# Filler order and weight-split timing in the last self-attention turn, where the kernel hands over to cross-attention

A Trainium2 kernel in raw Bass, reviewed for correctness before it was run.

## The reference

~~~python
import numpy as np
import jax
import jax.numpy as jnp
def _softmax(x, axis=-1):
    return jax.nn.softmax(x, axis=axis)
def _gelu(x):
    return jax.nn.gelu(x, approximate=True)
def _silu(x):
    return jax.nn.silu(x)
def _sigmoid(x):
    return jax.nn.sigmoid(x)
def _layernorm(x, axis=-1, eps=1e-05):
    m = jnp.mean(x, axis=axis, keepdims=True)
    v = jnp.var(x, axis=axis, keepdims=True)
    return (x - m) / jnp.sqrt(v + eps)
def _scatter_add(tgt, idx, src, axis=0):
    return tgt.at[idx].add(src)
def _segment_sum(src, seg, n):
    return jax.ops.segment_sum(src, seg, n)
kernel_name = 'mk_decoder_postln_d1_seqx_r4_9bbc1a'
def setup_inputs(seed: int=0):
    np.random.seed(seed)
    _w = jnp.asarray
    def _rec_inputs():
        import jax
        import jax.numpy as jnp
        _rk = jax.random.key(seed)
        x = 7.22e-05 + 1 * jax.random.normal(jax.random.fold_in(_rk, 1), (8, 256, 512), jnp.float32)
        _lenS = 256 - jax.random.randint(jax.random.fold_in(_rk, 7), (8,), 0, max(1, 256 // 4) + 1, jnp.int32)
        _lenS2 = 256 - jax.random.randint(jax.random.fold_in(_rk, 8), (8,), 0, max(1, 256 // 4) + 1, jnp.int32)
        _ctx_512P = jax.random.normal(jax.random.fold_in(_rk, 11), (8, 16, 128), jnp.float32)
        _ctx_512c = jax.random.dirichlet(jax.random.fold_in(_rk, 511), 0.3 * jnp.ones((16,), jnp.float32), (8, 256))
        _ctx_512t = jnp.einsum('bsk,bkd->bsd', _ctx_512c, _ctx_512P)
        _ctx_512t = _ctx_512t * jax.lax.rsqrt(jnp.mean(jnp.square(_ctx_512t)) + 1e-12) * 0.953939
        ctx_512 = -0.000514642 + 1.00011 * (_ctx_512t + 0.3 * jax.random.normal(jax.random.fold_in(_rk, 611), (8, 256, 128), jnp.float32))
        return (x, ctx_512)
    x, ctx_512 = _rec_inputs()
    def _L0_attn_setup():
        import math
        import jax, jax.numpy as jnp
        import numpy as np
        N_EMBD = 512
        N_HEAD = 16
        N_KV_HEAD = 4
        HEAD_DIM = N_EMBD // N_HEAD
        GROUP = N_HEAD // N_KV_HEAD
        key = jax.random.key(seed)
        ks = jax.random.split(key, 6)
        B, T = (2, 512)
        s = 1.0 / math.sqrt(N_EMBD)
        x = jax.random.normal(ks[0], (B, T, N_EMBD), dtype=jnp.float32)
        Wq = jax.random.normal(ks[1], (N_EMBD, N_HEAD * HEAD_DIM), dtype=jnp.float32) * s
        Wk = jax.random.normal(ks[2], (N_EMBD, N_KV_HEAD * HEAD_DIM), dtype=jnp.float32) * s
        Wv = jax.random.normal(ks[3], (N_EMBD, N_KV_HEAD * HEAD_DIM), dtype=jnp.float32) * s
        Wo = jax.random.normal(ks[4], (N_EMBD, N_EMBD), dtype=jnp.float32) * s
        return {'x': x, 'Wq': Wq, 'Wk': Wk, 'Wv': Wv, 'Wo': Wo}
    _L0_attn_all = _L0_attn_setup()
    _L0_attn_in = {k: v for k, v in _L0_attn_all.items() if k in ('Wq', 'Wk', 'Wv', 'Wo')}
    del _L0_attn_all
    def _L0_xattn_setup():
        import jax, jax.numpy as jnp
        import numpy as np
        B, S, H, NH, L = (2, 512, 512, 16, 128)
        HD = H // NH
        key = jax.random.key(seed)
        k1, k2, k3, k4, k5 = jax.random.split(key, 5)
        scale = 0.02
        return {'q': jax.random.normal(k1, (B, S, H), dtype=jnp.float32), 'latent_kv': jax.random.normal(k2, (B, S, L), dtype=jnp.float32), 'Wq': jax.random.normal(k3, (H, H), dtype=jnp.float32) * scale, 'Wkv_expand': jax.random.normal(k4, (2 * H, L), dtype=jnp.float32) * scale, 'Wout': jax.random.normal(k5, (H, H), dtype=jnp.float32) * scale}
    _L0_xattn_all = _L0_xattn_setup()
    _L0_xattn_in = {k: v for k, v in _L0_xattn_all.items() if k in ('Wq', 'Wkv_expand', 'Wout')}
    del _L0_xattn_all
    def _L0_ffn_setup():
        import jax, jax.numpy as jnp
        import numpy as np
        import math
        B, S, D = (2, 512, 512)
        P = 4
        PW = 2
        L = 2
        STD = 0.02
        EPS = 1e-05
        def _layer_norm(x, g, b):
            m = jnp.mean(x, axis=-1, keepdims=True)
            v = jnp.mean(jnp.square(x - m), axis=-1, keepdims=True)
            return (x - m) * jax.lax.rsqrt(v + EPS) * g + b
        key = jax.random.key(seed)
        ks = jax.random.split(key, 16)
        n = lambda k, shape: jax.random.normal(k, shape, dtype=jnp.float32) * STD
        inp = {'x': jax.random.normal(ks[0], (B, S, D), dtype=jnp.float32), 'amp_w': n(ks[1], (D, D)), 'amp_b': jnp.zeros((D,), jnp.float32), 'ph_w': n(ks[2], (D, D)), 'ph_b': jnp.zeros((D,), jnp.float32), 'ent_w': n(ks[3], (L, D, P * D)), 'ent_b': jnp.zeros((L, P * D), jnp.float32), 'ent_pw': n(ks[4], (L, P * D, D)), 'ent_pb': jnp.zeros((L, D), jnp.float32), 'path_w': n(ks[5], (L, PW, D, D)), 'path_b': jnp.zeros((L, PW, D), jnp.float32), 'phase': jax.random.normal(ks[6], (L, PW, D), dtype=jnp.float32), 'ln3_g': jnp.ones((L, D), jnp.float32), 'ln3_b': jnp.zeros((L, D), jnp.float32), 'ln4_g': jnp.ones((L, D), jnp.float32), 'ln4_b': jnp.zeros((L, D), jnp.float32)}
        return inp
    _L0_ffn_all = _L0_ffn_setup()
    _L0_ffn_in = {k: v for k, v in _L0_ffn_all.items() if k in ('amp_w', 'amp_b', 'ph_w', 'ph_b', 'ent_w', 'ent_b', 'ent_pw', 'ent_pb', 'path_w', 'path_b', 'phase', 'ln3_g', 'ln3_b', 'ln4_g', 'ln4_b')}
    del _L0_ffn_all
    return {'x': x, 'ctx_512': ctx_512, 'L0_attn_Wq': _L0_attn_in['Wq'], 'L0_attn_Wk': _L0_attn_in['Wk'], 'L0_attn_Wv': _L0_attn_in['Wv'], 'L0_attn_Wo': _L0_attn_in['Wo'], 'L0_xattn_Wq': _L0_xattn_in['Wq'], 'L0_xattn_Wkv_expand': _L0_xattn_in['Wkv_expand'], 'L0_xattn_Wout': _L0_xattn_in['Wout'], 'L0_ffn_amp_w': _L0_ffn_in['amp_w'], 'L0_ffn_amp_b': _L0_ffn_in['amp_b'], 'L0_ffn_ph_w': _L0_ffn_in['ph_w'], 'L0_ffn_ph_b': _L0_ffn_in['ph_b'], 'L0_ffn_ent_w': _L0_ffn_in['ent_w'], 'L0_ffn_ent_b': _L0_ffn_in['ent_b'], 'L0_ffn_ent_pw': _L0_ffn_in['ent_pw'], 'L0_ffn_ent_pb': _L0_ffn_in['ent_pb'], 'L0_ffn_path_w': _L0_ffn_in['path_w'], 'L0_ffn_path_b': _L0_ffn_in['path_b'], 'L0_ffn_phase': _L0_ffn_in['phase'], 'L0_ffn_ln3_g': _L0_ffn_in['ln3_g'], 'L0_ffn_ln3_b': _L0_ffn_in['ln3_b'], 'L0_ffn_ln4_g': _L0_ffn_in['ln4_g'], 'L0_ffn_ln4_b': _L0_ffn_in['ln4_b']}
def reference(x, ctx_512, L0_attn_Wq, L0_attn_Wk, L0_attn_Wv, L0_attn_Wo, L0_xattn_Wq, L0_xattn_Wkv_expand, L0_xattn_Wout, L0_ffn_amp_w, L0_ffn_amp_b, L0_ffn_ph_w, L0_ffn_ph_b, L0_ffn_ent_w, L0_ffn_ent_b, L0_ffn_ent_pw, L0_ffn_ent_pb, L0_ffn_path_w, L0_ffn_path_b, L0_ffn_phase, L0_ffn_ln3_g, L0_ffn_ln3_b, L0_ffn_ln4_g, L0_ffn_ln4_b):
    import jax
    import jax.numpy as jnp
    def _L0_attn_ref(x, Wq, Wk, Wv, Wo):
        import math
        import jax, jax.numpy as jnp
        import numpy as np
        N_EMBD = 512
        N_HEAD = 16
        N_KV_HEAD = 4
        HEAD_DIM = N_EMBD // N_HEAD
        GROUP = N_HEAD // N_KV_HEAD
        B, T, _ = x.shape
        q = (x @ Wq).reshape(B, T, N_HEAD, HEAD_DIM).transpose(0, 2, 1, 3)
        k = (x @ Wk).reshape(B, T, N_KV_HEAD, HEAD_DIM).transpose(0, 2, 1, 3)
        v = (x @ Wv).reshape(B, T, N_KV_HEAD, HEAD_DIM).transpose(0, 2, 1, 3)
        k = jnp.repeat(k, GROUP, axis=1)
        v = jnp.repeat(v, GROUP, axis=1)
        scale = 1.0 / math.sqrt(HEAD_DIM)
        att = jnp.einsum('bhqd,bhkd->bhqk', q, k) * scale
        causal = jnp.tril(jnp.ones((T, T), dtype=bool))
        att = jnp.where(causal[None, None], att, -jnp.inf)
        att = jax.nn.softmax(att, axis=-1)
        y = jnp.einsum('bhqk,bhkd->bhqd', att, v)
        y = y.transpose(0, 2, 1, 3).reshape(B, T, N_EMBD)
        return y @ Wo
    def _L0_xattn_ref(q, latent_kv, Wq, Wkv_expand, Wout):
        import jax, jax.numpy as jnp
        import numpy as np
        B, S, H, NH, L = (2, 512, 512, 16, 128)
        HD = H // NH
        b, sq, _ = q.shape
        sk = latent_kv.shape[1]
        qp = q @ Wq.T
        kv = latent_kv @ Wkv_expand.T
        k, v = jnp.split(kv, 2, axis=-1)
        qh = qp.reshape(b, sq, NH, HD).transpose(0, 2, 1, 3)
        kh = k.reshape(b, sk, NH, HD).transpose(0, 2, 1, 3)
        vh = v.reshape(b, sk, NH, HD).transpose(0, 2, 1, 3)
        inv_sqrt_d = 1.0 / jnp.sqrt(jnp.float32(HD))
        scores = jnp.einsum('bhqd,bhkd->bhqk', qh, kh) * inv_sqrt_d
        causal = jnp.tril(jnp.ones((sq, sk), dtype=bool))
        scores = jnp.where(causal, scores, jnp.finfo(scores.dtype).min)
        attn = jax.nn.softmax(scores, axis=-1)
        out = jnp.einsum('bhqk,bhkd->bhqd', attn, vh)
        out = out.transpose(0, 2, 1, 3).reshape(b, sq, H)
        return out @ Wout.T
    def _L0_ffn_ref(x, amp_w, amp_b, ph_w, ph_b, ent_w, ent_b, ent_pw, ent_pb, path_w, path_b, phase, ln3_g, ln3_b, ln4_g, ln4_b):
        import jax, jax.numpy as jnp
        import numpy as np
        import math
        B, S, D = (2, 512, 512)
        P = 4
        PW = 2
        L = 2
        STD = 0.02
        EPS = 1e-05
        def _layer_norm(x, g, b):
            m = jnp.mean(x, axis=-1, keepdims=True)
            v = jnp.mean(jnp.square(x - m), axis=-1, keepdims=True)
            return (x - m) * jax.lax.rsqrt(v + EPS) * g + b
        amp = jax.nn.sigmoid(x @ amp_w + amp_b)
        ph = jnp.tanh(x @ ph_w + ph_b) * math.pi
        h = (jnp.cos(ph) + jnp.sin(ph)) * amp
        for l in range(L):
            e = h @ ent_w[l] + ent_b[l]
            ent = e @ ent_pw[l] + ent_pb[l]
            h = _layer_norm(h + ent, ln3_g[l], ln3_b[l])
            t = jnp.einsum('bsd,pdf->pbsf', h, path_w[l]) + path_b[l][:, None, None, :]
            mod = jnp.cos(phase[l]) + jnp.sin(phase[l])
            interf = jnp.sum(t * mod[:, None, None, :], axis=0)
            h = _layer_norm(h + interf, ln4_g[l], ln4_b[l])
        return h
    x = _layernorm(x + _L0_attn_ref(x, L0_attn_Wq, L0_attn_Wk, L0_attn_Wv, L0_attn_Wo), axis=-1)
    x = _layernorm(x + _L0_xattn_ref(x, ctx_512, L0_xattn_Wq, L0_xattn_Wkv_expand, L0_xattn_Wout), axis=-1)
    x = _layernorm(x + _L0_ffn_ref(x, L0_ffn_amp_w, L0_ffn_amp_b, L0_ffn_ph_w, L0_ffn_ph_b, L0_ffn_ent_w, L0_ffn_ent_b, L0_ffn_ent_pw, L0_ffn_ent_pb, L0_ffn_path_w, L0_ffn_path_b, L0_ffn_phase, L0_ffn_ln3_g, L0_ffn_ln3_b, L0_ffn_ln4_g, L0_ffn_ln4_b), axis=-1)
    return x
_drawn_inputs = setup_inputs
def setup_inputs(seed=0):
    import zlib
    import numpy as np
    out = dict(_drawn_inputs(seed))
    spreads = {'L0_ffn_amp_b': (0.0, 0.1),
     'L0_ffn_ph_b': (0.0, 0.1),
     'L0_ffn_ent_b': (0.0, 0.1),
     'L0_ffn_ent_pb': (0.0, 0.1),
     'L0_ffn_path_b': (0.0, 0.1),
     'L0_ffn_ln3_g': (1.0, 0.2),
     'L0_ffn_ln3_b': (0.0, 0.1),
     'L0_ffn_ln4_g': (1.0, 0.2),
     'L0_ffn_ln4_b': (0.0, 0.1)}
    factors = {'L0_xattn_Wq': 21.679}
    for name, (base, spread) in spreads.items():
        noise = np.random.default_rng([zlib.crc32(name.encode()), seed]).standard_normal(out[name].shape)
        drawn = base * np.exp(spread * noise) if base else spread * noise
        out[name] = jnp.asarray(drawn.astype(out[name].dtype))
    for name, factor in factors.items():
        out[name] = (out[name] * factor).astype(out[name].dtype)
    return out
~~~

## The kernel before

This version passed the check below.

Parts that the change does not touch are left out, as marked.

~~~python
from contextlib import ExitStack
import concourse.bass as bass
from concourse import mybir
F32 = mybir.dt.float32
F32R = mybir.dt.float32r
BF16 = mybir.dt.bfloat16
ALU = mybir.AluOpType
ACT = mybir.ActivationFunctionType
AX = mybir.AxisListType
P = 128
B, S, D = 8, 256, 512
L = 128
NH, HD = 16, 32
NKV = 4
KT = D // P
TT = S // P
HG = P // HD
NG = NH // HG
EW = 4 * D
ET = EW // P
NL, NP = 2, 2
BT = 4
NB = B * S // (BT * P)
EPS = 1e-5
SCALE = HD ** -0.5
MASKED = -1e30
SQRT_HALF = 0.5 ** 0.5
PI = 3.141592653589793
N_COLS = 2 * KT + 2 * (2 * NL - 1) * KT
MOD_LINKS = 12
KV = NKV * HD
OFF_K = 0
OFF_V = OFF_K + KT * KV
OFF_Q = OFF_V + KT * KV
OFF_WO = OFF_Q + KT * D
W_ATT = OFF_WO + KT * D
OFF_CKV, OFF_CQ, OFF_COUT = 0, OFF_Q, OFF_WO
OFF_AMP, OFF_PH = 0, KT * D
OFF_ENT = [0, 2 * KT * D]
OFF_PATH = [KT * D, 3 * KT * D]
W_FFN = 4 * KT * D
# ... lines 42 to 86 left out
def wait_alone(eng, sem, value, s_passed):
    eng.wait_ge(sem, value)
    eng.sem_inc(s_passed, 1)
def split_products(t, out, lhs, rhs, kts, first=True, last=True):
    for n, k in enumerate(kts):
        for m, (a, b) in enumerate(((0, 0), (0, 1), (1, 0))):
            ins = t.matmul(out, lhs(a, k), rhs(b, k), start=first and n == 0 and m == 0,
                           stop=last and n == len(kts) - 1 and m == 2, skip_group_check=True)
    return ins
def build(nc, A):
    with ExitStack() as whole:
        def sem(name):
            return whole.enter_context(nc.semaphore(name))
        def sb(ctx, name, shape, dt=F32):
            return ctx.enter_context(nc.sbuf_tensor(name, shape, dt))
        banks = [whole.enter_context(nc.psum_tensor(f"bank{i}", [P, 512], F32)) for i in range(8)]
        ident = sb(whole, "ident", [P, P])
        with ExitStack() as over:
            zone_raw = sb(over, "zone_raw", [P, 2 * 2 * KT * D])
        zone = sb(whole, "zone", [P, 2 * 2 * KT * D], F32R)
        xb0 = sb(whole, "xb0", [P, BT, D])
        s_const, s_passed = sem("s_const"), sem("s_passed")
        with ExitStack() as over:
            ffn = FeedForward(whole, over, sb, sem, A, zone, xb0, s_passed)
        attention = attention_phase(nc, whole, sb, sem, A, banks, zone, zone_raw, xb0, ident, s_const, s_passed, ffn)
        begin, *feed_forward = ffn_phase(sem, A, banks, zone, ident, s_passed, ffn, *attention[5:])
        with nc.Block() as block:
            @block.sync
            def _(q):
                for part in (attention[0], feed_forward[0]):
                    part(q)
            @block.gpsimd
            def _(g):
                begin(g)
                for part in (attention[1], feed_forward[1]):
                    part(g)
            @block.scalar
            def _(s):
                for part in (attention[2], feed_forward[2]):
                    part(s)
            @block.vector
            def _(v):
                for part in (attention[3], feed_forward[3]):
                    part(v)
            @block.tensor
            def _(t):
                for part in (attention[4], feed_forward[4]):
                    part(t)
class Turn:
    def __init__(self, before, own, after, base, r=None, stride=0, last=False):
        self.last = last
        self.before, self.own, self.after = before, own, after
        self.base, self.r, self.stride = base, r, stride
        self.par = base % 2
        self.unit, self.units = 0, 0
    def lin(self, per, off=0):
        const = per * self.base + off
        return const if self.r is None else self.r * (per * self.stride) + const
    def groups(self, first, per=1, off=0):
        return self.lin(per * NG, per * (first + 1) + off)
    def steps(self):
        return NG if self.own else 2
    def copied_by_scalar(self):
        return (0,) if self.own == "self" else (0, 1)
    def scored(self, i):
        return self.own is not None
    def turned(self, i):
        return i > 0 if self.before is None else (self.own is not None or i == 0)
    def closed(self, i):
        return i > 1 if self.before is None else (self.own is not None or i < 2)
    def group_kind(self, i):
        return self.own if i >= 0 else self.before
    def fillers(self, i):
        own, after = self.own, self.after
        wo = {"self": "wo", "cross": "wout", None: None}[self.before]
        U, out = ("fu", None), [[], [], [], []]
        if own == "self":
            out[0] += [("vt", 0), ("sq", 2), ("sq", 3)] if wo else [("sv", 1), ("sq", 3)]
            if after == "self" and wo:
                out[1] += [("sk", 0), ("sv", 0)]
                out[2] += [(wo, 0), ("sq", 0)]
                out[3] += [(wo, 1), ("sq", 1)]
            elif after == "self":
                out[1] += [("sk", 0), ("vt", 0)]
                out[2] += [("sq", 0), ("sv", 0)]
                out[3] += [("sq", 1)]
            else:
                out[1] += [("x1t", 0), ("x1t", 1), ("wo", 0)]
                out[2] += [("cq", 0), ("ck", 0), ("wo", 1), ("sp", 0)]
                out[3] += [("cq", 1), ("ck", 1), ("sp", 1)]
        elif own == "cross" and after:
            out[0] += [U, U, ("cq", 2), U] if wo != "wo" else [("cq", 2), ("cq", 3), ("sp", 2), U, U]
            if wo == "wo":
                out[1] += [("sp", 3), U, U, ("wo", 0), ("cv", 0), ("cv", 1), ("x1t", 0), U, U, ("x1t", 1), ("sp", 4)]
                out[2] += [U, ("wo", 1), ("ck", 0), ("sp", 5), U, ("cq", 0)]
                out[3] += [U, ("cq", 1), U, ("ck", 1)]
            else:
                out[1] += [U, ("cq", 3), U, ("cv", 0), ("cv", 1), ("x1t", 0), ("x1t", 1)]
                out[2] += [U, ("wout", 0), ("ck", 0), U, ("cq", 0)]
                out[3] += [U, ("wout", 1), U, ("cq", 1), ("ck", 1)] + ([("xt", 0), ("xt", 1)] if self.last else [])
        elif own == "cross":
            out[0] += [("cq", 2), ("cq", 3), ("gs", 0), ("gs", 1)]
            out[1] += [("cv", 0), ("wout", 0), ("cv", 1), ("gs", 2), ("gs", 3), ("gs", 4)]
            out[2] += [("xt", 2), ("xt", 3), ("wout", 1), ("gs", 5), ("gs", 6), ("gs", 7)]
            out[3] += [("ph", 0), ("amp", 0)]
        else:
            out[0] += [("ph", 1), ("amp", 1)]
            out[1] += [("ph", 2), ("amp", 2), ("wout", 0), ("wout", 1), ("eb", 0), ("eb", 1), ("ph", 3), ("amp", 3)]
        n, placed = self.unit, [name for slot in out for name in slot]
        for j, slot in enumerate(out):
            told = []
            for name in slot:
                if name != U:
                    told.append(name)
                    continue
                told.append(("fu", n))
                row = {1: n // 4 * 2 + 3, 3: n // 4 * 2 + 4}.get(n % 4, NL * ET)
                if row < NL * ET and ("sp", row) not in placed:
                    told.append(("sp", row))
                n += 1
            out[j] = told
        self.units = n - self.unit
        return out[i]
    def borrowed(self, i, j, n):
        if not self.own:
            return {(0, 0): 0, (0, 1): 1, (1, 0): 2, (1, 1): 0, (1, 4): T_BANKS[0], (1, 5): T_BANKS[1], (1, 6): 1, (1, 7): 2}.get((i, j))
        if n < 3:
            return None
        if self.own == "self" and self.after == "cross" and i == 2:
            return O_BANK if j == 2 else None
        if self.after is None and i == 1:
            return O_BANK if j == 2 else None
        unit = {2: 1 if n > 3 else None, 4: 2 if n > 6 else None}.get(j)
        return O_BANK if j == 1 else unit and T_BANKS[(UNITS_OF_STEP * (i - 1) + unit) % 2]
    def borrowed_unit(self, name):
        i, bank = self.slot[name], R_BANKS[self.at[name][0]]
        return next(u for u in (1, 2) if bank == T_BANKS[(UNITS_OF_STEP * (i - 1) + u) % 2])
    def products(self):
        return [item for i in range(self.steps()) for item in self.fillers(i) if item[0] not in NO_PRODUCT]
NO_PRODUCT = ("sp", "gs")
GATES = ("ph", "amp")
BY_VECTOR = ("eb",)
UNITS_OF_STEP = 3
PROLOGUE = [("sk", 0), ("sq", 0), ("sq", 1), ("sq", 2)]
SPLIT = ("sk", "sq", "ck", "cq", "x1t", "xt")
STACKED = ("sk", "sq", "ck", "cq")
P_BANKS = (3, 4)
T_BANKS, O_BANK = (5, 6), 7
S_BANKS = (0, 1, 2)
R_BANKS = P_BANKS + T_BANKS + (O_BANK,) + S_BANKS
class Products:
    def __init__(self, full, drained, s_hi):
        self.full, self.drained, self.s_hi = full, drained, s_hi
        self.made, self.split, self.turns_taken = [0] * len(R_BANKS), 0, 0
    def turn(self, turns):
        rounds = 1 if turns[0].r is None else turns[0].rounds
        made, split, taken = list(self.made), self.split, self.turns_taken
        for t in turns:
            t.at, t.hi_at, t.slot, t.past = {}, {}, {}, []
            for i in range(t.steps()):
                t.past.append(list(self.made))
                names = [name for name in t.fillers(i) if name[0] not in NO_PRODUCT]
                for j, name in enumerate(names):
                    t.slot[name] = i
                    self.count(t.at, t.hi_at, name, t.borrowed(i, j, len(names)))
# ... lines 252 to 294 left out
LOADS = 3 * 16
def attention_phase(nc, ctx, sb, sem, A, banks, zone, zone_raw, acc, ident, s_const, s_passed, ffn):
# ... lines 297 to 306 left out
    RR = 3
    raw = sb(ctx, "raw", [P, RR, 2, D])
    PW = S // 2 + S
    UNITS = "ABC"
# ... lines 311 to 321 left out
    GR = 2 * RR
# ... lines 323 to 326 left out
    WQ = 16
    WROWS = KT * P // WQ
# ... lines 329 to 366 left out
    pr = Products([sem(f"s1_full{i}") for i in range(len(R_BANKS))], [sem(f"s1_drained{i}") for i in range(len(R_BANKS))], sem("s1_hi"))
    pro = Turn(None, None, "self", -1)
    pro.at, pro.hi_at, pro.slot = {}, {}, {}
    for name in PROLOGUE:
        pr.count(pro.at, pro.hi_at, name)
    first = Turn(None, "self", "self", 0)
    selfs = [Turn("self", "self", "self", 1), Turn("self", "self", "self", 2)]
    last_self = Turn("self", "self", "cross", B - 1)
    first_cross = Turn("self", "cross", "cross", B)
    crosses = [Turn("cross", "cross", "cross", n, last=n == 2 * B - 2) for n in range(B + 1, 2 * B - 1)]
    last_cross = Turn("cross", "cross", None, 2 * B - 1)
    flush = Turn("cross", None, None, 2 * B)
    ROUNDS = (B - 2) // 2
    unit_at, unit_turn = 0, {}
    for ts in ([first], selfs, [last_self], [first_cross], *([t] for t in crosses), [last_cross], [flush]):
        for t in ts:
            if len(ts) == 2:
                t.r, t.rounds, t.stride = 0, ROUNDS, 2
            t.unit = unit_at
            t.fillers(0)
            unit_at += t.units
            for i in range(t.steps()):
                unit_turn.update({name[1]: t for name in t.fillers(i) if name[0] == "fu"})
        pr.turn(ts)
    assert unit_at == 2 * ET * NL
    def every_turn(eng, body):
        body(first)
        with eng.Fori(0, ROUNDS) as r:
            for t in selfs:
                t.r = r
                body(t)
        body(last_self)
        body(first_cross)
        for t in crosses:
            body(t)
        body(last_cross)
        body(flush)
    U = len(UNITS)
    raw_at, w_raw = 0, {}
    tiles = zone[:, :].rearrange("p (k h z d) -> p k h z d", k=4, h=2, z=2)
    gates = zone[:, :].rearrange("p (h c) -> p h c", h=2)
    for n, width in (("w_k", KT * KV), ("w_q", KT * D), ("w_v", KT * KV), ("w_o", KT * D)):
        w_raw[n] = zone_raw[:, raw_at:raw_at + width]
        raw_at += width
    s_wraw = {n: sem(f"s_raw_{n}") for n in w_raw}
    PARKED = 2 + KT
    PARKING = [2 * 4 * D + 2 * D, 2 * 4 * D + 3 * D] + [KT * KV + n * D for n in range(KT)]
    PARKED_FREE = 2
    modb = zone_raw[:, 3 * 4 * D:4 * 4 * D].rearrange("p (n d) -> p n d", n=NL * NP)
    s_wring = [sem(f"s_wring{i}") for i in range(PARKED + 2)]
    def piece_home(n):
        if n < PARKED:
            return zone_raw[:, PARKING[n]:PARKING[n] + D], s_wring[n], 16
        return x1b[:, n % 2, :], s_wring[PARKED + n % 2], 16 * ((n - PARKED) // 2 + 1)
    def gate_piece(g):
        return (g + OFF_PH // D) % (2 * KT)
    def piece_of(n):
        name, k, _ = CROSS_PIECES[n]
        return A[name][:, k * D:(k + 1) * D] if name == "w_ckv" else A[name][k * P:(k + 1) * P, :]
    s_whi, s_wlo, s_plo = sem("s_whi"), sem("s_wlo"), sem("s_plo")
    def by_columns(tile, i):
        return tile.rearrange("p (k n) -> p k n", k=KT)[:, :, i * P:(i + 1) * P]
    def by_rows(n, off):
        return [(n, [W(h, off + c, D) for h in range(2)], w_raw[n][:, c:c + D]) for c in range(0, w_raw[n].shape[1], D)]
    SELF_PIECES = by_rows("w_k", OFF_K) + [("w_q", [by_columns(w_q[:, h, :], i) for h in range(2)], by_columns(w_raw["w_q"], i)) for i in range(KT)] + \
                  by_rows("w_v", OFF_V) + by_rows("w_o", OFF_WO)
    CROSS_PIECES = [("w_ckv", 0, OFF_CKV)] + [("w_cq", c, OFF_CQ + c * D) for c in range(KT)] + [("w_ckv", 1, OFF_CKV + D)] + \
                   [("w_cout", c, OFF_COUT + c * D) for c in range(KT)]
    KEYS, QUERIES, VALUES, OUTPUTS = 1, 1 + KT, 2 + KT, 2 + 2 * KT
    C_KEYS, C_QUERIES, C_VALUES, C_OUTPUTS = OUTPUTS + 1, OUTPUTS + 1 + KT, OUTPUTS + 2 + KT, OUTPUTS + 2 + 2 * KT
    BY_GPSIMD = range(C_KEYS, C_QUERIES)
    def split_at(t, i, early):
        if t is first and i >= 2 and not early:
            return VALUES + 2 * (i - 2), VALUES + 2 * (i - 1)
        if t is last_self:
            return {(0, False): (OUTPUTS, C_KEYS + 2), (1, False): (C_KEYS + 2, C_QUERIES), (2, True): (C_QUERIES, C_VALUES)}.get((i, early), (0, 0))
        if t is first_cross and i >= 2 and not early:
            return C_VALUES + 2 * (i - 2), C_VALUES + 2 * (i - 1)
        return 0, 0
    if True:
        def sync(q):
            xT_of = A["xT"].rearrange("(k p) (b s) -> b p k s", p=P, b=B)
            ctx_of = A["ctxT"].rearrange("p (b s) -> b p s", b=B)
            x_of, x1_of, x2_of = (A[n].rearrange("b (t p) d -> b p t d", p=P) for n in ("x", "x1", "x2"))
            def load_weights(n):
                k = w_raw[n].shape[1] // A[n].shape[1]
                q.dma_start(w_raw[n].rearrange("p (k n) -> p k n", k=k), A[n].rearrange("(k p) n -> p k n", p=P)).then_inc(s_wraw[n], 16)
            def load_piece(n):
                if n >= PARKED + 2:
                    wait_alone(q, s_wlo, OUTPUTS + n - 2 + 1, s_passed)
                home, s_home, _ = piece_home(n)
                q.dma_start(home, piece_of(n)).then_inc(s_home, 16)
            def load_row(row):
                if row >= RR:
                    wait_alone(q, s_flo, row - RR + 1, s_passed)
                    wait_alone(q, s_fb, row - RR + 1, s_passed)
                l, kt = divmod(row, ET)
                for z, n in enumerate(("ent_wT", "ent_pw")):
                    q.dma_start(raw[:, row % RR, z, :], A[n][l, kt * P:(kt + 1) * P, :]).then_inc(s_fraw[row % RR], 16)
            def load_gate(g):
                if g < GR:
                    wait_alone(q, s_flo, NL * ET, s_passed)
                    wait_alone(q, s_fb, NL * ET, s_passed)
                else:
                    wait_alone(q, s_glo, g - GR + 1, s_passed)
                w, c = divmod(gate_piece(g), KT)
                q.dma_start(gate_raw[:, g % GR, :], A["gate_w"][w, c * P:(c + 1) * P, :]).then_inc(s_graw[g % GR], 16)
            def sum_out(t, n):
                l, m = n // (ET // 2 * KT), n % KT
                pr.wait_drained(q, t, ("fu", n))
                q.sem_inc(s_passed, 1)
                q.dma_start(A["fd"][l, 0][:, m, :], acc[:, m, :]).then_inc(s_fd[m], 16)
                if m == KT - 1:
                    wait_alone(q, s_fb, ET * (l + 1), s_passed)
                    q.dma_start(A["fd"][l, 0][:, KT, :], bias_sums[l]).then_inc(s_fd[KT], 16)
            def path_index(t):
                return t.par, (t.base // 2 if t.r is None else t.r + t.base // 2)
            def load_path(t):
                wait_alone(q, s_pst, t.lin(16), s_passed)
                l, k = path_index(t)
                q.dma_start(pair, A["path_w"][l][k]).then_inc(s_pw, 16)
            def store_path(t):
                wait_alone(q, s_pc, t.lin(1, 1), s_passed)
                l, k = path_index(t)
                q.dma_start(A["fd"][l, 1].rearrange("p k d -> k p d")[k], pair[:, 0, :]).then_inc(s_pst, 16)
            q.dma_start(xT_raw, xT_of[0]).then_inc(s_xT, 16)
            load_weights("w_k")
            load_weights("w_q")
            for l in range(NL):
                rows = slice(l * WROWS, (l + 1) * WROWS)
                q.dma_start(waves[rows, :].rearrange("r (w q) -> r w q", w=NP), A["phase"][l * NP * KT:(l + 1) * NP * KT, :].rearrange("(w k) (g q) -> (k g) w q", w=NP, q=WQ)).then_inc(s_phase, 16)
            load_weights("w_v")
            for l in range(NL):
                q.dma_start(path_rows[l * WROWS:(l + 1) * WROWS, :].rearrange("r (w q) -> r w q", w=NP), A["path_b"][l].rearrange("w (r q) -> r w q", q=WQ)).then_inc(s_pb, 16)
            def store(t):
                wait_alone(q, s_norm, t.lin(TT), s_passed)
                to = x1_of[t.lin(1, -1)] if t.before == "self" else x2_of[t.lin(1, -1 - B)]
                q.dma_start(to, xres[:, :, :]).then_inc(s_xo, 16)
                if t.r is not None:
                    wait_alone(q, s_xo, t.lin(16), s_passed)
            def stack_q(t, name, n):
                kind, i = name
                pr.wait_drained(q, t, name)
                q.sem_inc(s_passed, 1)
                if n.base > 0:
                    wait_alone(q, s_S, n.lin(U * NG, U * (i + 1 - NG)), s_passed)
                for row, part in enumerate((0, 1, 0)):
                    q.dma_start(q3[row:K3:3, i, :, :].bitcast(F32), stage[:, i, part, :].bitcast(F32)).then_inc(s_qst[i], 16)
            def stack_k(t, name, n):
                kind, i = name
                pr.wait_drained(q, t, name)
                q.sem_inc(s_passed, 1)
                if kind == "sk" and n.base > 1:
                    wait_alone(q, s_S, n.lin(U * NG, -U * NG), s_passed)
                if kind == "ck":
                    wait_alone(q, s_S, n.lin(U * NG, U * (2 * i + 2 - NG)), s_passed)
                for row, part in enumerate((0, 0, 1)):
# ... lines 524 to 530 left out
            def stack(t, name):
                n = t if name[0] in ("sq", "cq") and name[1] >= 2 and t is not pro else next_turn(t)
                if name[0] in ("sk", "ck"):
                    stack_k(t, name, n)
                elif name[0] in ("sq", "cq"):
                    stack_q(t, name, n)
            for name in PROLOGUE:
# ... lines 538 to 541 left out
            def body(t):
# ... lines 543 to 621 left out
                for i in range(t.steps()):
                    for name in t.fillers(i):
                        if name[0] == "sp":
                            if name[1] == 0:
                                store_path(t)
# ... lines 627 to 640 left out
        def gpsimd(g):
# ... lines 642 to 659 left out
            HALF = D // 2
            halves = (slice(0, HALF), slice(HALF, D))
            def piece_lo(n):
                off, src = CROSS_PIECES[n - OUTPUTS][2], piece_home(n - OUTPUTS)[0]
                g.wait_ge(s_whi, n + 1)
                for c in halves:
                    ins = g.tensor_tensor(W(1, off + c.start, HALF), src[:, c], W(0, off + c.start, HALF).bitcast(F32), ALU.subtract)
                ins.then_inc(s_plo, 1)
            def body(t):
# ... lines 669 to 713 left out
                for i in range(t.steps()):
# ... lines 715 to 723 left out
                    for name in t.fillers(i):
                        if name[0] in ("wo", "wout"):
                            rstd_of(name)
                        elif name[0] == "sp":
                            row_lo(name[1])
                    if t.own == "self" and i == (1 if t is last_self else 3 if t is first else 2):
# ... lines 730 to 739 left out
            M = 1.5 * 2 ** 23
# ... lines 741 to 757 left out
        def scalar(s):
            def weights(first, last):
                for n in range(first, last):
                    if n < OUTPUTS:
                        name, (to, _), src = SELF_PIECES[n]
                        s.wait_ge(s_wraw[name], 16)
                    else:
                        m = n - OUTPUTS
                        to, (src, s_home, value) = W(0, CROSS_PIECES[m][2], D), piece_home(m)
                        s.wait_ge(s_home, value)
                    s.activation(to, src, ACT.Copy).then_inc(s_whi, 1)
            def hi(t, name, out, scale=1.0):
                pr.wait_full(s, t, name)
                src = pr.tile(t, name, banks)[:, 0:512 if len(out.shape) == 3 else out.shape[1]]
# ... lines 772 to 774 left out
            def values(t, name, out):
                pr.wait_full(s, t, name)
                pr.drain(t, name, s.activation(out, pr.tile(t, name, banks)[:, 0:out.shape[1]], ACT.Copy))
            def projection(t, name):
                kind, i = name
                if kind in ("sq", "cq"):
                    uses = t.lin(LOADS, LOADS if i < 2 else 0)
                    if t.base > 0 or (i < 2 and t.base == 0):
                        s.wait_ge(s_qst[i], uses)
                    hi(t, name, stage[:, i, 0, :], SCALE)
                elif kind == "sk":
                    if t.base >= 0:
                        s.wait_ge(s_kst, t.lin(LOADS, LOADS))
                    hi(t, name, kstage[:, 0, 0:S])
                elif kind == "ck":
                    s.wait_ge(s_kst, t.lin(2 * LOADS, LOADS * (B + i) - 2 * LOADS * (B - 1)))
                    hi(t, name, kstage[:, 0, :])
# ... lines 792 to 795 left out
                elif kind == "cv":
                    values(t, name, cv[:, i, :])
                elif kind == "sp":
                    row_hi(i)
                elif kind == "gs":
# ... lines 801 to 805 left out
            def row_hi(row):
                if row == 0:
                    s.wait_ge(s_wlo, OUTPUTS + PARKED)
                if row == 3:
                    s.wait_ge(s_pc, B)
# ... lines 811 to 815 left out
            def gate(m):
# ... lines 817 to 820 left out
                pr.drain(t_ph, ("ph", m), ffn.phase(s, m, pr.tile(t_ph, ("ph", m), banks)))
# ... lines 822 to 824 left out
                pr.drain(t_amp, ("amp", m), ffn.amplitude(s, m, pr.tile(t_amp, ("amp", m), banks)))
# ... lines 826 to 838 left out
            def body(t):
# ... lines 840 to 872 left out
                for i in range(t.steps()):
                    step(i)
                    weights(*split_at(t, i, True))
                    for name in t.fillers(i):
                        if name[0] not in GATES + BY_VECTOR:
                            projection(t, name)
                    if t is first_cross and i == 2:
                        pr.wait_full(s, t, ("wo", TT - 1))
                    weights(*split_at(t, i, False))
                    if t is last_cross and i == NG - 1:
                        s.preload_act_table_set("silu_and_others")
# ... lines 884 to 895 left out
        def vector(v):
            def weights(first, last):
                for n in range(first, last):
                    if n < OUTPUTS:
                        _, (hi, to), src = SELF_PIECES[n]
                    else:
                        (hi, to), src = (W(h, CROSS_PIECES[n - OUTPUTS][2], D) for h in range(2)), piece_home(n - OUTPUTS)[0]
                    if n in BY_GPSIMD:
                        continue
# ... lines 905 to 910 left out
            def lo(t, name, hi, out, scale=1.0):
                pr.wait_hi(v, t, name)
                src = pr.tile(t, name, banks)[:, 0:512 if len(out.shape) == 3 else out.shape[1]]
# ... lines 914 to 916 left out
            def projection(t, name):
                kind, i = name
                if kind in ("sq", "cq"):
                    lo(t, name, stage[:, i, 0, :], stage[:, i, 1, :], SCALE)
                elif kind == "sk":
                    lo(t, name, kstage[:, 0, 0:S], kstage[:, 1, 0:S])
                elif kind == "ck":
                    lo(t, name, kstage[:, 0, :], kstage[:, 1, :])
                elif kind == "x1t":
# ... lines 926 to 930 left out
                elif kind == "eb":
                    pr.wait_full(v, t, name)
                    pr.drain(t, name, v.tensor_tensor(ffn.bias[:, 2 * i, :], pr.tile(t, name, banks)[:, :], ffn.ent_bias[:, i, :], ALU.add))
# ... lines 934 to 937 left out
                elif kind == "sv":
                    pr.wait_full(v, t, name)
                    pr.drain(t, name, v.tensor_copy(vT, pr.tile(t, name, banks)[:, 0:S]))
                    pr.wait_drained(v, t, name)
                    v.sem_inc(s_vT, 1)
                elif kind == "vt":
                    pr.wait_full(v, t, name)
                    pr.drain(t, name, v.tensor_copy(sv[:, t.par, :, :], pr.tile(t, name, banks)[:, 0:S].rearrange("p (t k) -> p t k", t=TT)))
                elif kind == "sp":
                    row_bias(i)
                elif kind == "fu":
# ... lines 949 to 961 left out
            def add_unit(t, name):
# ... lines 963 to 965 left out
                if chunk == 0:
                    if l:
                        v.wait_ge(s_fd[m], 16 * l)
                    ins = v.tensor_copy(acc[:, m, :], pr.tile(t, name, banks)[:, :])
                else:
                    pr.wait_drained(v, unit_turn[n - KT], ("fu", n - KT))
                    ins = v.tensor_tensor(acc[:, m, :], pr.tile(t, name, banks)[:, :], acc[:, m, :], ALU.add)
# ... lines 973 to 980 left out
            def body(t):
# ... lines 982 to 1015 left out
                def add_and_measure(name):
# ... lines 1017 to 1020 left out
                    ins = v.tensor_tensor(xres[:, i, :], pr.tile(t, name, banks)[:, :], xres[:, i, :], ALU.add)
# ... lines 1022 to 1034 left out
                for i in range(t.steps()):
# ... lines 1036 to 1039 left out
                    if ready and not (t is last_self and i == 2):
                        normalise(*ready)
                        ready = None
                    weights(*split_at(t, i, True))
                    for name in t.fillers(i):
                        if name[0] in ("wo", "wout"):
                            done, ready = ready, add_and_measure(name)
                            if done:
# ... lines 1048 to 1050 left out
                    if ready and i == t.steps() - 1:
                        normalise(*ready)
                    weights(*split_at(t, i, False))
                    if t is flush and i == 0:
                        ffn.half_columns(v)
# ... lines 1056 to 1062 left out
        def tensor(t_):
            def free(t, name):
                pr.wait_free(t_, t, name)
                i, bank = t.slot.get(name, 0), R_BANKS[t.at[name][0]]
                if bank in T_BANKS and t.own and (t.before or i > 0):
                    t_.wait_ge(s_cp[t.borrowed_unit(name)], t.groups(i - 1))
# ... lines 1069 to 1072 left out
            def feature_major(t, name, w, src, kts, at=0):
                free(t, name)
                pr.filled(t, name, split_products(t_, pr.tile(t, name, banks)[:, 0:S], w, src, kts))
            def token_major(t, name, src, w, kts, width):
                free(t, name)
                pr.filled(t, name, split_products(t_, pr.tile(t, name, banks)[:, 0:width], src, w, kts))
            def weight(off, h, row, first_, n):
                return W(h, off + row * D + first_, n)
            def project_out(t, name, off):
# ... lines 1082 to 1086 left out
                pr.filled(t, name, split_products(t_, pr.tile(t, name, banks)[:, :], lambda h, c: oT[:, par, h, c, i * P:(i + 1) * P],
                                                  lambda h, c: weight(off, h, c, 0, D), range(KT)))
            def fused(t, name):
# ... lines 1090 to 1095 left out
                bank = pr.tile(t, name, banks)
                ins = split_products(t_, bank[:, :], lambda h, k: tiles[:, (row + k) % 4, h, 0, cols],
                                     lambda h, k: tiles[:, (row + k) % 4, h, 1, :], range(2), last=not starts)
                if starts:
                    ins = t_.matmul(bank[:, cols], ident[:, :], ident[:, :], start=False, stop=True, skip_group_check=True)
                pr.filled(t, name, ins)
            def projection(t, name):
# ... lines 1103 to 1114 left out
                elif kind == "vt":
                    t_.wait_ge(s_vT, t.lin(1, 1))
                    free(t, name)
                    for u in range(TT):
                        ins = t_.transpose(pr.tile(t, name, banks)[:, u * KV:(u + 1) * KV], vT[:, u * P:(u + 1) * P], ident[:, :])
                    pr.filled(t, name, ins)
                elif kind in ("sq", "cq"):
                    par, off = nxt if i < 2 or t is pro else own, OFF_Q if kind == "sq" else OFF_CQ
                    if kind == "cq" and i == 0:
                        for u in range(TT):
                            pr.wait_drained(t_, t, ("x1t", u))
                    feature_major(t, name, lambda h, c: weight(off, h, c, i * P, P), lambda h, c: xT[:, par, h, c, :], range(KT))
                elif kind == "ck":
# ... lines 1128 to 1130 left out
                    for g in (0, 1):
                        ins = split_products(t_, pr.tile(t, name, banks)[:, g * S:(g + 1) * S], lambda h, c: weight(OFF_CKV, h, 0, (2 * i + g) * P, P),
# ... lines 1133 to 1136 left out
                elif kind == "fu":
                    fused(t, name)
                elif kind == "wo":
                    project_out(t, name, OFF_WO)
                elif kind == "wout":
                    project_out(t, name, OFF_COUT)
                elif kind == "x1t":
# ... lines 1144 to 1146 left out
                    for c in range(KT):
                        ins = t_.transpose(pr.tile(t, name, banks)[:, c * P:(c + 1) * P], x1b[:, i, c * P:(c + 1) * P], ident[:, :])
                    pr.filled(t, name, ins)
                elif kind == "xt":
# ... lines 1151 to 1156 left out
                    for c in range(KT):
                        ins = t_.transpose(pr.tile(t, name, banks)[:, c * P:(c + 1) * P], src[:, c * P:(c + 1) * P], ident[:, :])
                    pr.filled(t, name, ins)
                elif kind == "eb":
# ... lines 1161 to 1163 left out
                    pr.filled(t, name, t_.matmul(pr.tile(t, name, banks)[:, :], ffn.ones[:, :], ffn.sums[:, i, :], start=True, stop=True))
                elif kind in GATES:
# ... lines 1166 to 1170 left out
                    pr.filled(t, name, gate_products(t_, pr.tile(t, name, banks), gates, xT, kind, i))
# ... lines 1172 to 1176 left out
            def body(t):
# ... lines 1178 to 1188 left out
                def scores(i, u, kh, qh):
# ... lines 1190 to 1194 left out
                    for c, j in enumerate(heads):
                        ins = t_.matmul(bank[:, c * width:(c + 1) * width], qh[:, j, at:at + P], kh[:, j, 0:width], start=c == 0, stop=c == len(heads) - 1, skip_group_check=True)
                    ins.then_inc(s_S, 1)
                def transposes(i, u):
# ... lines 1199 to 1209 left out
                def outputs(i):
# ... lines 1211 to 1225 left out
                    for kt in range(2):
                        for j in range(HG):
                            v_ = cv[:, kt, HD * (HG * g + j):HD * (HG * g + j + 1)] if own == "cross" else sv[:, par, kt, HD * j:HD * (j + 1)]
                            t_.matmul(bank[HD * j:HD * (j + 1), kt * P:S], v_, probT[:, j, kt * S:S + kt * P],
                                      start=kt == 0, stop=kt == 1, skip_group_check=True)
                    t_.wait_ge(s_wide, n)
                    for qt in range(TT):
                        ins = t_.transpose(bank[:, S + qt * P:S + (qt + 1) * P], rwide[:, i % 2, qt, :], ident[:, :])
                    ins.then_inc(s_O, 1)
                for i in range(t.steps()):
# ... lines 1236 to 1244 left out
                    for name in t.fillers(i):
                        if t is last_self and name == ("ck", 0):
                            t_.wait_ge(s_wlo, C_KEYS)
                        if t is last_self and name == ("cq", 0):
                            t_.wait_ge(s_plo, len(BY_GPSIMD))
                        if t is first_cross and name == ("cv", 0):
                            t_.wait_ge(s_wlo, C_VALUES)
                        if name in (("wo", 0), ("wout", 0)):
                            t_.wait_ge(s_wlo, OUTPUTS if name[0] == "wo" else C_OUTPUTS)
                        if name[0] not in NO_PRODUCT:
                            projection(t, name)
# ... lines 1256 to 1268 left out
def ffn_order(last):
    UN = 2 * NL * BT
# ... lines 1271 to 1379 left out
def ffn_phase(sem, A, banks, zone, ident, s_passed, ffn, scores_free, stored):
    UN = 2 * NL * BT
# ... lines 1382 to 1398 left out
    LN = UN + BT
    NORMS = list(range(UN - BT + 1)) + [u for i in range(BT - 1) for u in (UN + i, UN - BT + i + 1)] + [UN + BT - 1]
    LAST_NORMS = list(range(UN - BT + 2)) + [u for i in range(BT - 2) for u in (UN + i, UN - BT + i + 2)] + [UN + BT - 2, UN + BT - 1]
    norms = [NORMS] * (NB - 1) + [LAST_NORMS]
    number = [{u: n + 1 for n, u in enumerate(order)} for order in norms]
    BY_GPSIMD = BT // 2
    plan_pro = Plan(full, drained)
    BANKS = T_BANKS + (O_BANK,) + P_BANKS + S_BANKS
# ... lines 1407 to 1420 left out
    def shift(s, k):
        c = 2 * KT + 2 * KT * s + KT + k
        return cols[:, c:c + 1]
    if True:
        def sync(q):
            x2_of = A["x2"].rearrange("(n b) (t p) d -> n p (b t) d", p=P, b=BT // TT)
# ... lines 1427 to 1670 left out
def layout(inputs):
# ... lines 1672 to 1677 left out
    wckv = a["xattn_Wkv_expand"].T
    wo = a["attn_Wo"].reshape(NKV, NH // NKV, HD, D).transpose(1, 0, 2, 3).reshape(D, D)
    col = lambda v: v.reshape(-1, P).T
    g3, b3, g4, b4 = (a[f"ffn_{n}"] for n in ("ln3_g", "ln3_b", "ln4_g", "ln4_b"))
    return {
# ... lines 1683 to 1687 left out
        "w_q": c(wq),
        "w_o": c(wo),
        "w_cq": c(heads_inside(a["xattn_Wq"].T)),
        "w_ckv": c(np.concatenate([heads_inside(wckv[:, :D]), wckv[:, D:]], axis=1)),
# ... lines 1692 to 1704 left out
def kernel(**inputs):
    import concourse.bacc as bacc
    from concourse.bass_utils import run_bass_kernel_spmd
    nc = bacc.Bacc("TRN2", target_bir_lowering=False, num_devices=1)
    arrays = layout(inputs)
    A = {n: nc.dram_tensor(f"in_{n}", v.shape, mybir.dt.from_np(v.dtype), kind="ExternalInput").ap() for n, v in arrays.items()}
    A["out"] = nc.dram_tensor("out", (B, S, D), F32, kind="ExternalOutput").ap()
    for n, shape in (("x1", (B, S, D)), ("x2", (B, S, D)), ("fd", (NL, 2, P, KT + 1, D)), ("mod", (NL, NP, KT, P)), ("path_bias", (NL, D))):
        A[n] = nc.dram_tensor(n, shape, F32, kind="Internal").ap()
# ... lines 1714 to 1717 left out
~~~

## The change

In the last self-attention turn the first cross-attention queries and keys must wait for freshly split cross weights. The change puts the second output projection, `("wo", 1)`, ahead of `("cq", 0)` and `("ck", 0)` in step 2, so TensorE has ready work during that wait. The split of the cross value weights moves from the start of step 2 to its end, because no turn before the first cross turn reads them. The first feed-forward row, `("sp", 0)`, moves to the head of step 3, since its guard, a wait on `s_wlo` for 16, counts the split of those weights.

~~~diff
--- before.py
+++ after.py
@@ -171,10 +171,10 @@
                 out[2] += [("sq", 0), ("sv", 0)]
                 out[3] += [("sq", 1)]
             else:
                 out[1] += [("x1t", 0), ("x1t", 1), ("wo", 0)]
-                out[2] += [("cq", 0), ("ck", 0), ("wo", 1), ("sp", 0)]
-                out[3] += [("cq", 1), ("ck", 1), ("sp", 1)]
+                out[2] += [("wo", 1), ("cq", 0), ("ck", 0)]
+                out[3] += [("sp", 0), ("cq", 1), ("ck", 1), ("sp", 1)]
         elif own == "cross" and after:
             out[0] += [U, U, ("cq", 2), U] if wo != "wo" else [("cq", 2), ("cq", 3), ("sp", 2), U, U]
             if wo == "wo":
                 out[1] += [("sp", 3), U, U, ("wo", 0), ("cv", 0), ("cv", 1), ("x1t", 0), U, U, ("x1t", 1), ("sp", 4)]
@@ -438,9 +438,9 @@
     def split_at(t, i, early):
         if t is first and i >= 2 and not early:
             return VALUES + 2 * (i - 2), VALUES + 2 * (i - 1)
         if t is last_self:
-            return {(0, False): (OUTPUTS, C_KEYS + 2), (1, False): (C_KEYS + 2, C_QUERIES), (2, True): (C_QUERIES, C_VALUES)}.get((i, early), (0, 0))
+            return {(0, False): (OUTPUTS, C_KEYS + 2), (1, False): (C_KEYS + 2, C_QUERIES), (2, False): (C_QUERIES, C_VALUES)}.get((i, early), (0, 0))
         if t is first_cross and i >= 2 and not early:
             return C_VALUES + 2 * (i - 2), C_VALUES + 2 * (i - 1)
         return 0, 0
     if True:
~~~

## The check

The check is the build for the chip, then a run in the instruction-level simulator with its race detector on. The run must end, and the outputs must be finite and agree with the reference within bounds. The ways it can end:

A. it passes
B. a data race: two accesses to the same memory (SBUF, PSUM or DRAM) that nothing orders, a PSUM bank conflict among them
C. a semaphore race: a wait that different increments can meet, or an increment or clear that is not ordered with a wait and can change what the wait sees
D. deadlock or hang: instructions wait on each other for ever, whether the build finds the cycle, the simulator stops, or the run times out
E. NaN or inf turns up in an output or on the way
F. wrong values: finite, but they differ from the reference by more than the check allows
G. a read of memory that was never written or still holds another tile's data, or an access out of bounds
H. the build refuses the kernel: no space, an operand or instruction that the hardware rules do not allow, or a check of the builder such as low-precision accumulation
I. the chip stops the program with an error

## The review, before the run

Every engine walks the same `t.fillers(i)`, so the reorder reaches all five streams together. The questions are banks, weight pieces, parked memory and cross-engine cycles.

**Piece numbers.** With KT = 4, `OUTPUTS` = 10, `C_KEYS` = 11, `C_QUERIES` = 15 and `C_VALUES` = 16. The moved range (15, 16) is one piece, the second half of `w_ckv`, written at W offset 512 over the old value weights. The last `sv` ran a turn earlier. Its reader is `cv` in `first_cross`, behind `t_.wait_ge(s_wlo, C_VALUES)`. `("ck", 0)` needs `s_wlo` ≥ 11, from the piece split at the end of step 0. `("cq", 0)` needs `s_plo` ≥ 4. Neither needs piece 15. Safe.

**Parked memory.** Row 0 overwrites zone tile 0 (columns 0 to 4D), where pieces 2 to 4 are parked at D, 2D and 3D. Piece 5 is parked at 4D in tile 1.
- The guard is `s.wait_ge(s_wlo, OUTPUTS + PARKED)`, that is 16. ScalarE and VectorE both split piece 15 at the end of step 2, and `("sp", 0)` now comes in step 3, so the wait can be met. Left in step 2, ScalarE would have waited on its own later work; the two edits belong together.
- GpSimd's reads of pieces 1 to 4 are also ordered. ScalarE's `hi` of `("cq", 0)` waits for a product that TensorE starts only after `s_plo` ≥ 4.

**PSUM banks.** `borrowed` goes by position.
- Before, cq0 and ck0 took the two P banks and wo1 took `O_BANK`. Now wo1 and cq0 take the P banks and ck0 takes `O_BANK`.
- Step 2 still makes one product per bank, so counts and P rotation entering step 3 are unchanged.
- wo1 follows x1t0 and cq0 follows wo0. Both are drained by VectorE in step 1.
- ck0 follows x1t1 in `O_BANK`. Its 512 columns fit one bank, as wo1's did. sq2 and x1t1 already use this bank as split products in this turn, and `pr.tile` picks the bank for every reader.
- All drains here remain VectorE's.

**VectorE and GpSimd.** The exception `not (t is last_self and i == 2)` leaves wo0 pending at step 2. Then `done, ready = ready, add_and_measure(name)` measures wo1 and normalises wo0, the same relative order as before. wo1 is normalised at the start of step 3. rstd of wo0 comes from GpSimd's step 1. The piece_lo work must precede GpSimd's step 2 fillers; otherwise the earlier version would have cycled through cq0 and wo1.

**ScalarE.** The `s1_hi` order is still cq0, ck0, cq1, ck1. ck0 waits for `s_kst` ≥ 384 and ck1 for 432, the latter after ck0's stacking, which sync still issues in step 2.

**Sync.** stack_q for cq0 waits for `s_S` ≥ 87 and stack_k for ck0 waits for 90, which the scores of steps 0 and 1 reach. `store_path` waits for `s_pc` ≥ 8, produced by the last self turn. It comes before cq1 and ck1 are stacked, as before the change. If a row load follows it and waits for row 0 to be consumed, the row work is the first filler of step 3 on the three compute engines and needs no later sync instruction. No cycle.

**Rows.** The order stays 0, 1, 2, and rows 0 and 1 still precede `("fu", 0)`. Arithmetic and shapes are unchanged.

**Least trust.** The lines after `store_path(t)` in sync are not shown. An action tied to step 2 that waits for the last `s_pst`, or reuses `pair`, would now run before the store and hang or race. The visible code hangs this work on the filler name, and nothing stands before the fillers inside sync's step loop.

Chances: A 0.85, B 0.05, C 0.02, D 0.05, E 0.005, F 0.01, G 0.01, H 0.004, I 0.001.

Forecast: A.

## The result

The version passed the check. It also gave the right result on a Trainium2 chip.

## An earlier try

An earlier version of this change deadlocked:

~~~text
DeadlockException: Deadlock detected!
simulate(): machine quiescent with 48 timeline(s) still parked — deadlock:
  core 0 I-1473: parked on SemWait { wait: SyncWait { sync_type: semaphore, id: 127, ant_name: Some("s_fhi"), wait_mode: sem_ge_imm, wait_value: Some(1), wait_reg: None }, receive_overhead_ns: 35 }
  core 0 I-1474: parked on DeviceAcquire { device: Engine { engine: Pool, component: WAIT_STAGE }, role: OTHER, parts: DeviceParts { mask: 65535, mode: 0 } }
  core 0 I-1475: parked on DeviceAcquire { device: Engine { engine: Pool, component: WAIT_STAGE }, role: OTHER, parts: DeviceParts { mask: 65535, mode: 0 } }
  core 0 I-1476: parked on DeviceAcquire { device: Engine { engine: Pool, component: WAIT_STAGE }, role: OTHER, parts: DeviceParts { mask: 65535, mode: 0 } }
  core 0 I-1478: parked on DeviceAcquire { device: Engine { engine: Pool, component: WAIT_STAGE }, role: OTHER, parts: DeviceParts { mask: 65535, mode: 0 } }
  core 0 I-3076: parked on SemWait { wait: SyncWait { sync_type: semaphore, id: 221, ant_name: Some("s_wlo"), wait_mode: sem_ge_imm, wait_value: Some(16), wait_reg: None }, receive_overhead_ns: 4 }
[cut]
~~~

From that version to this one:

~~~diff
--- before.py
+++ after.py
@@ -166,20 +166,20 @@
                 out[1] += [("sk", 0), ("sv", 0)]
                 out[2] += [(wo, 0), ("sq", 0)]
                 out[3] += [(wo, 1), ("sq", 1)]
             elif after == "self":
                 out[1] += [("sk", 0), ("vt", 0)]
                 out[2] += [("sq", 0), ("sv", 0)]
                 out[3] += [("sq", 1)]
             else:
                 out[1] += [("x1t", 0), ("x1t", 1), ("wo", 0)]
-                out[2] += [("wo", 1), ("cq", 0), ("ck", 0), ("sp", 0)]
-                out[3] += [("cq", 1), ("ck", 1), ("sp", 1)]
+                out[2] += [("wo", 1), ("cq", 0), ("ck", 0)]
+                out[3] += [("sp", 0), ("cq", 1), ("ck", 1), ("sp", 1)]
         elif own == "cross" and after:
             out[0] += [U, U, ("cq", 2), U] if wo != "wo" else [("cq", 2), ("cq", 3), ("sp", 2), U, U]
             if wo == "wo":
                 out[1] += [("sp", 3), U, U, ("wo", 0), ("cv", 0), ("cv", 1), ("x1t", 0), U, U, ("x1t", 1), ("sp", 4)]
                 out[2] += [U, ("wo", 1), ("ck", 0), ("sp", 5), U, ("cq", 0)]
                 out[3] += [U, ("cq", 1), U, ("ck", 1)]
             else:
                 out[1] += [U, ("cq", 3), U, ("cv", 0), ("cv", 1), ("x1t", 0), ("x1t", 1)]
                 out[2] += [U, ("wout", 0), ("ck", 0), U, ("cq", 0)]
@@ -433,19 +433,19 @@
     CROSS_PIECES = [("w_ckv", 0, OFF_CKV)] + [("w_cq", c, OFF_CQ + c * D) for c in range(KT)] + [("w_ckv", 1, OFF_CKV + D)] + \
                    [("w_cout", c, OFF_COUT + c * D) for c in range(KT)]
     KEYS, QUERIES, VALUES, OUTPUTS = 1, 1 + KT, 2 + KT, 2 + 2 * KT
     C_KEYS, C_QUERIES, C_VALUES, C_OUTPUTS = OUTPUTS + 1, OUTPUTS + 1 + KT, OUTPUTS + 2 + KT, OUTPUTS + 2 + 2 * KT
     BY_GPSIMD = range(C_KEYS, C_QUERIES)
     def split_at(t, i, early):
         if t is first and i >= 2 and not early:
             return VALUES + 2 * (i - 2), VALUES + 2 * (i - 1)
         if t is last_self:
-            return {(0, False): (OUTPUTS, C_KEYS + 2), (1, False): (C_KEYS + 2, C_QUERIES), (3, False): (C_QUERIES, C_VALUES)}.get((i, early), (0, 0))
+            return {(0, False): (OUTPUTS, C_KEYS + 2), (1, False): (C_KEYS + 2, C_QUERIES), (2, False): (C_QUERIES, C_VALUES)}.get((i, early), (0, 0))
         if t is first_cross and i >= 2 and not early:
             return C_VALUES + 2 * (i - 2), C_VALUES + 2 * (i - 1)
         return 0, 0
     if True:
         def sync(q):
             xT_of = A["xT"].rearrange("(k p) (b s) -> b p k s", p=P, b=B)
             ctx_of = A["ctxT"].rearrange("p (b s) -> b p s", b=B)
             x_of, x1_of, x2_of = (A[n].rearrange("b (t p) d -> b p t d", p=P) for n in ("x", "x1", "x2"))
             def load_weights(n):
~~~

## Which parts matter

Each of these was run through the same check:

- the change without its part at lines 175 to 176 (from `out[2] += [("cq", 0), ("ck", 0), ("wo", 1), ("sp", 0)]`) of the kernel before: deadlocked ("DeadlockException: Deadlock detected! / simulate(): machine quiescent with 44 timeline(s) still parked — deadlock: /   core 0 I-1473: parked on SemWait { wait: SyncWait { sync_type: semaphore, id: 127, ant_name: Some("s_fhi"), wait_mode: sem_ge_imm, wait_value: Some(1), wait_reg: None }, receive_overhead_ns: 35 }")
- the change without its part at lines 442 to 442 (from `return {(0, False): (OUTPUTS, C_KEYS + 2), (1, False): (C_KEYS + 2, C_`) of the kernel before: passed the check

## Why

The change does not deadlock on the parked-weights guard because, in ScalarE's program, that wait still comes after ScalarE's own share of the work it waits for.

**The guard and the split.** `row_hi` runs on ScalarE and begins with `if row == 0:` and `s.wait_ge(s_wlo, OUTPUTS + PARKED)`. With KT = 4, `OUTPUTS` is 10 and `PARKED` is 6, so it waits for 16. The sixteenth piece is number 15, which is the range `(C_QUERIES, C_VALUES)` that the change moves.

ScalarE makes the high half of that piece in `weights(*split_at(t, i, False))`, which stands after the filler loop of a step. The low half is the rest after the high half is subtracted, so the count on `s_wlo` cannot pass this piece before ScalarE has made it (VectorE's lines for it are left out). In this version that is the end of step 2, and `("sp", 0)` is the first filler of step 3. The holder comes first in code order and the waiter second, so ScalarE does not block itself.

**The runs decide this.**
- The filler edit left out: `("sp", 0)` stays a filler of step 2 while the split stands after those fillers. The waiter precedes the holder in ScalarE's own program. This deadlocked.
- The earlier try: `("sp", 0)` in step 2 and the split at `(3, False)`. It has the same order, one step further apart, and it deadlocked.
- The split edit left out: the split stays at the start of step 2 and `("sp", 0)` is in step 3. This passed.

So the dependence has one direction. Moving the split needs the filler move, while the filler move stands alone. The tool text of the earlier try fits: a wait on `s_wlo` for 16 and a wait on `s_fhi` for 1 are both parked. The text does not name the engine of the `s_wlo` wait, and `t_.wait_ge(s_wlo, C_VALUES)` also waits for 16. That it is `row_hi` is read from the code. Keeping the new fillers with the split at `(3, False)` would again put the wait before its holder (not run).

**Parked memory.** `PARKING` puts cross pieces 2 to 4 (numbers 12 to 14) at columns D to 4D and cross piece 5 (number 15) at 4D. Each tile of `zone` is 4D columns wide, so these lie in tiles 0 and 1. Row 0 would need only tile 0 to be free, but the single wait for 16 also covers row 1, which comes later in step 3.

**The piece's reader.** Piece 15 is the value half of `w_ckv`. TensorE reads it for `("cv", 0)` in `first_cross`, behind `t_.wait_ge(s_wlo, C_VALUES)`. The `("cq", 0)` and `("ck", 0)` products wait for `s_plo` of 4 and `s_wlo` of 11 and read pieces 11 to 14 and piece 10, so neither needs the moved piece.

**PSUM banks.** `borrowed` assigns banks by position. In step 2 the third product gets `O_BANK`: that was `("wo", 1)` and is now `("ck", 0)`. `("wo", 1)` and `("cq", 0)` take the P banks. The step still makes three products, and `("ck", 0)` writes two slices of S = 256 columns, which fill the 512-column bank exactly. In the lines shown, TensorE, ScalarE and VectorE find the tile through `pr.tile`, so the swap reaches each of them.

**Not settled.** The lines that write the rows, raise `s_wlo` for the pieces GpSimd splits, and follow `store_path(t)` are left out. The pass covers them without showing them. No timing is printed, so whether the change saves time is open.

## On a chip

This version also gave the right result on a Trainium2 chip, so the simulator's verdict is confirmed for that run. The Trainium skill's page "PSUM — Partial Sum Buffer" states that the hardware neither arbitrates nor stalls when two engines meet in one bank and quadrant. Engine timings other than those of the two runs therefore rest on the semaphores around the swapped banks, some of which stand in lines left out.

## The review in hindsight

The forecast was right. The deciding step was computing the guard as 16, placing piece 15 at the end of step 2 on both splitting engines, and noting that `("sp", 0)` now comes in step 3. The remark "Left in step 2, ScalarE would have waited on its own later work" fits the run without the filler edit, which deadlocked; the part of its message that is printed does not name ScalarE.

One phrase goes too far: "the two edits belong together". The run with only the filler edit passed, so only the split move depends on the other edit.

The place given least trust, the lines after `store_path(t)` in sync, held no fault. That doubt was fair, as those lines are left out.

## What to carry to other kernels

When work is moved later in one engine's program, list every wait whose count includes that work, and check that none stands earlier in the same engine's program, counting work that reaches the semaphore through another engine, as ScalarE's high half does here. Then look for cycles that pass through other engines' waits. Within a step, the place counts as well: a wait inside the filler loop precedes a split that follows the loop, and that alone deadlocked here. When two edits come together, test each direction of the dependence separately, because one of them may stand alone.
